# A change to a kernel

A Trainium2 kernel in raw Bass. Each change is traced through the code before it is run; then its result is given, and at the end why.

## The inputs

From the reference program:

~~~python
kernel_name = 'mk_perceiver_d1_seqx_r8_75bda9'
~~~

The reference program's inputs, by name, type and shape:

~~~text
x: float32 [16, 64, 128]
ctx_1024: float32 [16, 1601, 128]
L0_xattn_ln1_g: float32 [128]
L0_xattn_ln1_b: float32 [128]
L0_xattn_ln2_g: float32 [128]
L0_xattn_ln2_b: float32 [128]
L0_xattn_Wq: float32 [128, 1024]
L0_xattn_Wkv: float32 [128, 2048]
L0_xattn_Wo: float32 [1024, 128]
L0_attn_Wq: float32 [256, 128]
L0_attn_Wk: float32 [256, 128]
L0_attn_Wv: float32 [256, 128]
L0_attn_Wo: float32 [128, 256]
L0_attn_lq1: float32 [16, 8]
L0_attn_lk1: float32 [16, 8]
L0_attn_lq2: float32 [16, 8]
L0_attn_lk2: float32 [16, 8]
L0_attn_rms_scale: float32 [16]
L0_ffn_gate_w: float32 [8, 128]
L0_ffn_gate_b: float32 [8]
L0_ffn_expert_w: float32 [8, 128, 128]
L0_ffn_expert_b: float32 [8, 128]
~~~

## The kernel

This version passes the check below. Parts that the changes do not touch are left out, as marked.

~~~python
import concourse.bass as bass
from concourse import mybir
from contextlib import ExitStack
F32 = mybir.dt.float32
F16 = mybir.dt.float16
BF16 = mybir.dt.bfloat16
ALU = mybir.AluOpType
ACT = mybir.ActivationFunctionType
AX = mybir.AxisListType
B, NQ, D = 16, 64, 128
NCTX = 1601
H, DH = 16, 64
COLS = H * NQ
FULL = NCTX // 128
REST = NCTX - FULL * 128
TILES = FULL + 1
UNITS = TILES + 1
LAT = TILES
HALF = COLS // 2
# ... lines 20 to 25 left out
TB = 8
# ... lines 27 to 31 left out
    def plus(self, d):
        return Turn(self.off + d, self.i, self.step)
    def times(self, per, add=0):
# ... lines 35 to 38 left out
    def __init__(self, sem, per=1):
        self.sem, self.per = sem, per
    def upto(self, turn, k=0):
        return turn.times(self.per, k + 1)
MAXIMA = 32
# ... lines 44 to 74 left out
def perceiver(nc, x, ctx_in, ln1_g, ln1_b, ln2_g, ln2_b, Wq, Wkv, Wo, aWq, aWk, aWv, aWo,
              lq1, lk1, lq2, lk2, rms_scale, gate_w, gate_b, expert_w, expert_b, out):
    es = ExitStack()
    with es:
        def sb(name, shape, dt=F32):
            return es.enter_context(nc.sbuf_tensor(name, shape, dt))
        def sem(name, per=1):
            return Signal(es.enter_context(nc.semaphore(name)), per)
        ident = sb("ident", [128, 128])
# ... lines 84 to 87 left out
        rcol = sb("rcol", [128, 8])
# ... lines 89 to 103 left out
        o_sb = part(8192, 2048).rearrange("p (k n) -> p k n", k=2)
# ... lines 105 to 108 left out
        At = part(6144, 1024).rearrange("p (h m) -> p h m", m=64)
        AT = part(7168, 1024).rearrange("p (h n) -> p h n", n=128)
        prod = [part(8192 + 1024 * p, 1024).rearrange("p (e o) -> p e o", o=D) for p in range(2)]
# ... lines 112 to 136 left out
        srow = sb("srow", [1, COLS])
        attnT = sb("attnT", [128, B * NQ])
        st = sb("st", [128, 16, 6])
        sm = sb("sm", [128, 8, 16])
# ... lines 141 to 143 left out
        mhalf = sb("mhalf", [128, 16])
# ... lines 145 to 148 left out
        diag = xres[:].rearrange("p (k j) n -> p k j n", k=2)
        rb = hn[:].rearrange("p t d -> p (t d)")
# ... lines 151 to 169 left out
        o_hi = lT[:].bitcast(F16).rearrange("p (c n) -> p c n", c=2)
        o_lo = ew[:].rearrange("p e o -> p (e o)").bitcast(F16).rearrange("p (c n) -> p c n", c=2)
        eb = sb("eb", [NE, 128])
        S = es.enter_context(nc.psum_tensor("S", [128, 4, 512], F32))
        OA = es.enter_context(nc.psum_tensor("OA", [128, 2, 512], F32))
# ... lines 175 to 197 left out
        rstd_rdy = sem("rstd_rdy")
# ... lines 199 to 209 left out
        oa_free = sem("oa_free")
        pe_item = {k: sem("pe_" + k, n) for k, n in
                   (("q", 4), ("t", 4), ("m", MAXIMA), ("mt", 2), ("sr", 1), ("bc", 2), ("pj", 1))}
        q_hi_done = sem("q_hi_done", 4)
        free = {"q": sem("q_lo_done", 4), "t": sem("t_copied", 4), "m": sem("m_reduced", MAXIMA),
                "mt": sem("m_row", 2), "ol": sem("ol_copied", 2), "sr": sem("recip_done"),
                "bc": sem("rb_copied", 2), "pj": sem("pj_copied", 1)}
        diag_done = sem("diag_done", 2)
        o_normed = sem("o_normed", 2)
        o_hi_done = sem("o_hi_done", 2)
        o_split = sem("o_split", 2)
# ... lines 221 to 227 left out
        srow_done = sem("srow_done")
# ... lines 229 to 233 left out
        def load_raw(sp, turn):
            p = turn.off % 2
            b = turn.times(1)
            first = ctx_in[bass.ds(b, 1), 0:FULL * 128, :] if turn.i is not None else ctx_in[b:b + 1, 0:FULL * 128, :]
            last = ctx_in[bass.ds(b, 1), FULL * 128:NCTX, :] if turn.i is not None else ctx_in[b:b + 1, FULL * 128:NCTX, :]
            sp.dma_start(raw[p][:, 0:FULL, :],
                         first.rearrange("o (p t) d -> p (o t) d", t=FULL)).then_inc(ld_raw[p].sem, 16)
            sp.dma_start(raw[p][0:REST, FULL, :],
                         last.rearrange("o p d -> p (o d)")).then_inc(ld_raw[p].sem, 16)
# ... lines 243 to 250 left out
        def stats_combine(P, n, link, half=0.5, st=st, sm=sm):
            mean_e, var_e, mean_o, var_o = (st[0:P, 0:n, k] for k in (1, 2, 4, 5))
            c = lambda k: sm[0:P, k, 0:n]
            nc.vector.tensor_tensor(c(2), mean_e, mean_o, ALU.subtract)
            nc.vector.tensor_tensor(c(3), var_e, var_o, ALU.add)
            link(nc.vector.tensor_tensor(c(4), mean_e, mean_o, ALU.add))
            nc.vector.tensor_scalar(c(0), c(4), half, None, ALU.mult)
            link(nc.vector.tensor_tensor(c(5), c(2), c(2), ALU.mult))
            link(nc.vector.scalar_tensor_tensor(c(6), c(5), 32.0, c(3), ALU.mult, ALU.add))
            return nc.vector.tensor_scalar(c(7), c(6), 1.0 / D, EPS, ALU.mult, ALU.add)
        def bn(turn, t):
            r = rows_of(t)
            return nc.vector.bn_stats(stc[0:r, t, :], raw[turn.off % 2][0:r, t, :])
        def token_group(t, turn, g):
            if g < 3:
                return t[turn.off % 2][:, 4 * g:4 * g + 4, 1:D]
# ... lines 267 to 272 stand in the diff
        Vb = sb("Vb", [128, 2, 8, 32])
        amx = sb("amx", [128, 4, 4, 2])
        asum = sb("asum", [128, 4, 4, 2])
        arc = sb("arc", [128, 4, 4, 2])
        Ob = sb("Ob", [128, 256])
        Osq = sb("Osq", [128, 256])
        Oc = sb("Oc", [128, 256])
        oms = sb("oms", [128, 3, SH])
        OcT = sb("OcT", [128, 2, 128])
# ... lines 282 to 287 stand in the diff
            "x1t", "x1", "h", "ht", "hcopy",
# ... lines 289 to 295 stand in the diff
        lam_in, lam_exp = sem("lam_in"), sem("lam_exp")
        rms_rdy = sem("rms_rdy")
        LAST = Turn(B - 1)
        def carry(pool, turn, site):
            if turn.i is not None:
# ... lines 301 to 307 stand in the diff
            link(ins)
            stats_combine(128, n, link).then_inc(var_rdy.sem, 1)
            dve.wait_ge(rstd_rdy.sem, turn_no)
            for t in range(n):
                ins = nc.vector.tensor_scalar(hn[:, t, :], xres[:, t, :], sm[:, 0, t:t + 1], sm[:, 1, t:t + 1],
                                              ALU.subtract, ALU.mult)
            return ins
        def small_weights_vector(dve, link):
            dve.wait_ge(ld_a.sem, LD_A)
            for k in range(2):
                ins = nc.vector.tensor_tensor(lp[:, k, :], lv[:, 2 * k, :], lv[:, 2 * k + 1, :], ALU.mult)
            link(ins)
            nc.vector.tensor_reduce(lsum[:], lp[:].rearrange("p k (h d) -> p k h d", d=SD), AX.X, ALU.add)\
              .then_inc(lam_in.sem, 1)
            nc.vector.tensor_scalar(rmsc[:], rmsc[:], 1.0 - 0.8, None, ALU.mult).then_inc(rms_rdy.sem, 1)
# ... lines 323 to 326 left out
        def lambdas_vector(dve, link):
            dve.wait_ge(lam_exp.sem, 1)
            link(nc.vector.tensor_tensor(nlam[:], lexp[:, 1, :], lexp[:, 0, :], ALU.subtract))
            link(nc.vector.tensor_scalar(nlam[:], nlam[:], -0.8, None, ALU.add))
        def small_weights_tensor(pe, g):
# ... lines 332 to 336 left out
            if g < 3:
                for c in range(4):
                    ins = nc.tensor.transpose(w[:, 128 * c:128 * c + 128], wpad[:, g, c, :], ident[:])
            if g == 3:
                for c in range(2):
                    nc.tensor.transpose(w[:, 128 * c:128 * c + 128], wv_sb[:, c, :], ident[:])
                    ins = nc.tensor.transpose(w[:, 256 + 128 * c:384 + 128 * c], woa_sb[:, 128 * c:128 * c + 128],
                                              ident[:])
            if g == 4:
                ins = nc.tensor.transpose(w[:, 0:NE], gw_sb[:], ident[0:NE, 0:NE])
# ... lines 347 to 371 left out
        def wait(eng, name, turn):
            eng.wait_ge(ta[name].sem, ta[name].upto(turn))
        def first(turn):
            return turn.i is None and turn.off == 0
        def more(turn):
            return turn.i is not None or turn.off < TB - 1
        def bc(ap, n):
            return ap.unsqueeze(len(ap.shape)).to_broadcast(list(ap.shape) + [n])
        def tail_vector(dve):
# ... lines 381 to 388 left out
            link(nc.vector.tensor_tensor(xf, S[:, 0:2, :].rearrange("p a n -> p (a n)"), xf, ALU.add))
            layer_norm(dve, link, TB, 3).then_inc(ta["h"].sem, 1)
            def maxima(t):
                wait(dve, "scores", t)
                nc.vector.tensor_reduce(amx[:].rearrange("p g c a -> p (g c a)"),
                                        S[:].rearrange("p g (k m) -> p (g k) m", m=64), AX.X, ALU.max)\
                  .then_inc(ta["max"].sem, 1)
            def shift(t):
                wait(dve, "max", t)
                nc.vector.tensor_tensor(A[:].rearrange("p g c a m -> p (g c a) m"),
                                        S[:].rearrange("p g (k m) -> p (g k) m", m=64),
                                        bc(amx[:].rearrange("p g c a -> p (g c a)"), 64), ALU.subtract)\
                  .then_inc(ta["shifted"].sem, 1)
            def attention(t):
                wait(dve, "exp", t)
                nc.vector.tensor_reduce(asum[:].rearrange("p g c a -> p (g c a)"),
                                        E[:].rearrange("p g c a m -> p (g c a) m"), AX.X, ALU.add)\
                  .then_inc(ta["sums"].sem, 1)
                wait(dve, "sums", t)
                if not first(t):
                    wait(dve, "t2", t.plus(-1))
                nc.vector.reciprocal(arc[:], asum[:]).then_inc(ta["r"].sem, 1)
                wait(dve, "r", t)
                nc.vector.tensor_tensor(arc[:, :, :, 1], arc[:, :, :, 1], nlam[:].rearrange("p (c g) -> p g c", c=4),
                                        ALU.mult).then_inc(ta["r2"].sem, 1)
                nc.vector.tensor_tensor(t1[:], E[:, :, :, 0, :], bc(arc[:, :, :, 0], 64), ALU.mult)\
                  .then_inc(ta["t1"].sem, 1)
                wait(dve, "t1", t)
                wait(dve, "t2", t)
                if not first(t):
                    wait(dve, "at_t", t.plus(-1))
                nc.vector.tensor_tensor(At[:].rearrange("p (c g) m -> p g c m", c=4), t1[:], t2[:], ALU.add)\
                  .then_inc(ta["attn"].sem, 1)
            def mean_squares(t):
                wait(dve, "ob", t)
                nc.vector.tensor_tensor(Osq[:], Ob[:], Ob[:], ALU.mult).then_inc(ta["sq"].sem, 1)
                wait(dve, "sq", t)
                nc.vector.tensor_reduce(oms[:, 0, :], Osq[:].rearrange("p (h d) -> p h d", h=SH), AX.X, ALU.add)\
                  .then_inc(ta["ms"].sem, 1)
                wait(dve, "ms", t)
                nc.vector.tensor_scalar(oms[:, 1, :], oms[:, 0, :], 1.0 / (2 * SD), EPS, ALU.mult, ALU.add)\
                  .then_inc(ta["ms2"].sem, 1)
            def group_norm(t):
                wait(dve, "ms3", t)
                if not first(t):
                    wait(dve, "oct_t", t.plus(-1))
                nc.vector.tensor_tensor(Oc[:].rearrange("p (h d) -> p h d", h=SH),
                                        Ob[:].rearrange("p (h d) -> p h d", h=SH), bc(oms[:, 2, :], 2 * SD),
                                        ALU.mult).then_inc(ta["oc"].sem, 1)
            def residual(t):
                wait(dve, "proj_o", t)
                nc.vector.tensor_tensor(tile_of(xres, t), W[1][:, 256:384], tile_of(xres, t), ALU.add)\
                  .then_inc(ta["x2"].sem, 1)
# ... lines 442 to 457 stand in the diff
            with dve.Fori(0, TB - 3) as i:
                middle(Turn(2, i, 1))
            t = Turn(TB - 1)
            middle(t, following=False)
            residual(t.plus(-1))
            mean_squares(t)
            group_norm(t)
            residual(t)
            wait(dve, "x2", t)
            layer_norm(dve, link, TB, 4).then_inc(ta["h2"].sem, 1)
            L = lambda k: lg[:, k, :, :]
            rk = rank[:].unsqueeze(1).to_broadcast([128, TB, NE])
            wait(dve, "logits", Turn(0))
            link(nc.vector.tensor_tensor(L(0), W[0][:, 0:64].rearrange("p (t e) -> p t e", t=TB),
                                         gbias[:].unsqueeze(1).to_broadcast([128, TB, NE]), ALU.add))
            def largest(src, dst, tmp, mxi, m2i):
                link(nc.vector.tensor_reduce(g1[:, mxi, :], src, AX.X, ALU.max))
                link(nc.vector.tensor_tensor(tmp, src, bc(g1[:, mxi, :], NE), ALU.is_equal))
                link(nc.vector.tensor_tensor(tmp, tmp, rk, ALU.mult))
                link(nc.vector.tensor_reduce(g1[:, m2i, :], tmp, AX.X, ALU.max))
                link(nc.vector.tensor_tensor(dst, tmp, bc(g1[:, m2i, :], NE), ALU.is_equal))
            largest(L(0), L(1), L(2), 0, 1)
            nc.vector.tensor_tensor(L(8), L(0), bc(g1[:, 0, :], NE), ALU.subtract).then_inc(ta["gexp_in"].sem, 1)
            link(nc.vector.scalar_tensor_tensor(L(3), L(1), -3e38, L(0), ALU.mult, ALU.add))
            largest(L(3), L(4), L(2), 2, 1)
            link(nc.vector.tensor_tensor(L(5), L(1), L(4), ALU.add))
            wait(dve, "gexp", Turn(0))
            link(nc.vector.tensor_tensor(L(6), L(9), L(5), ALU.mult))
            link(nc.vector.tensor_reduce(g1[:, 3, :], L(6), AX.X, ALU.add))
            link(nc.vector.reciprocal(g1[:, 2, :], g1[:, 3, :]))
            link(nc.vector.tensor_tensor(L(7), L(6), bc(g1[:, 2, :], NE), ALU.mult))
# ... lines 489 to 499 stand in the diff
                if not first(t):
                    wait(pool, "projv", t.plus(-1))
                src = tile_cols(hT, t).rearrange("p (j n) -> p j n", j=2)
                carry(pool, t, 0 + 0)
                nc.gpsimd.tensor_copy(hTd[:, :, 0, :], src)
                nc.gpsimd.tensor_copy(hTd[:, :, 1, :], src).then_inc(ta["hd"].sem, 1)
            def second_map(t):
                wait(pool, "r2", t)
                nc.gpsimd.tensor_tensor(t2[:], E[:, :, :, 1, :], bc(arc[:, :, :, 1], 64), ALU.mult)\
                  .then_inc(ta["t2"].sem, 1)
            def inverse_rms(t):
                wait(pool, "ms2", t)
                nc.gpsimd.tensor_tensor(oms[:, 2, :], oms[:, 1, :], mhalf[:], ALU.pow).then_inc(ta["ms3"].sem, 1)
# ... lines 513 to 520 left out
            with pool.Fori(0, TB - 2) as i:
                middle(Turn(1, i, 1))
            t = Turn(TB - 1)
            second_map(t)
            inverse_rms(t.plus(-1))
# ... lines 526 to 534 stand in the diff
                    n += 1
                    pool.wait_ge(tail_pool.sem, n)
                pool.wait_ge(ex_b.sem, t + 1)
                nc.gpsimd.tensor_tensor(xb[:, t, :], xb[:, t, :], pr[:, 0, :], ALU.add).then_inc(ex_add.sem, 1)
        def tail_scalar(act):
# ... lines 540 to 546 left out
            def values(t):
                wait(act, "projv", t)
                if first(t):
# ... lines 550 to 552 left out
                nc.scalar.copy(Vb[64:128, :, :, 16:32], v[64:128, :, :, 16:32]).then_inc(ta["vb"].sem, 1)
            def exp(t):
                wait(act, "shifted", t)
                if not first(t):
# ... lines 557 to 564 left out
            def outputs(t):
                wait(act, "pv", t)
                if not first(t):
                    wait(act, "oc", t.plus(-1))
                nc.scalar.copy(Ob[:], W[0][:, 0:256]).then_inc(ta["ob"].sem, 1)
            def columns_out(t):
                wait(act, "oct_t", t)
                nc.scalar.copy(OcT[:].rearrange("p c n -> p (c n)"), W[1][:, 0:256]).then_inc(ta["oct"].sem, 1)
            queries_keys(Turn(0))
            values(Turn(0))
            queries_keys(Turn(1))
# ... lines 576 to 588 stand in the diff
            with act.Fori(0, TB - 3) as i:
                middle(Turn(1, i, 1))
            middle(Turn(TB - 2), next_but_one=False)
            middle(Turn(TB - 1), following=False, next_but_one=False)
            columns_out(Turn(TB - 1))
# ... lines 594 to 599 left out
        def tail_tensor(pe):
            mm = nc.tensor.matmul
            pe.wait_ge(free["pj"].sem, free["pj"].upto(LAST))
            pe.wait_ge(lo_done.sem, lo_done.upto(LAST, LAT))
            for t in range(TB):
                ins = nc.tensor.transpose(S[:, t // 4, 128 * (t % 4):128 * (t % 4) + 128],
                                          attnT[:, 128 * t:128 * t + 128], ident[:])
            ins.then_inc(ta["x1t"].sem, 1)
            wait(pe, "h", Turn(0))
            for t in range(TB):
                ins = nc.tensor.transpose(S[:, 2 + t // 4, 128 * (t % 4):128 * (t % 4) + 128], hn[:, t, :], ident[:])
            ins.then_inc(ta["ht"].sem, 1)
            def project(t):
                if first(t):
                    pe.wait_ge(free["bc"].sem, free["bc"].upto(LAST, 1))
# ... lines 615 to 624 stand in the diff
                ins.then_inc(ta["projqk"].sem, 1)
            def project_values(t):
                wait(pe, "hd", t)
                if first(t):
                    wait(pe, "qk", t)
                for j in range(2):
                    ins = mm(OA[:, 0, 256 * j:256 * j + 256], hTd[:, j, :, :].rearrange("p a n -> p (a n)"), wvaT[:],
                             start=True, stop=True)
                ins.then_inc(ta["projv"].sem, 1)
            def self_scores(t):
                if not first(t):
                    wait(pe, "shifted", t.plus(-1))
                wait(pe, "qk", t)
                for c in range(4):
                    for j in range(2):
                        for g in range(4):
                            r = slice(32 * g, 32 * g + 32)
                            mm(S[64 * j:64 * j + 64, g, 128 * c:128 * c + 128], identb[:, 64 * j:64 * j + 64],
                               mask[:].unsqueeze(1).to_broadcast([128, 2, NQ]), start=True, stop=False)
                            ins = mm(S[64 * j:64 * j + 64, g, 128 * c:128 * c + 128], Qs[r, c, 64 * j:64 * j + 64],
                                     Ks[r, c, j, :, :].rearrange("p a m -> p (a m)"), start=False, stop=True,
                                     tile_position=(32 * g, 64 * j))
                ins.then_inc(ta["scores"].sem, 1)
            def transpose_attention(t):
                wait(pe, "attn", t)
                for h in range(8):
                    ins = nc.tensor.transpose(OA[:, h // 4, 128 * (h % 4):128 * (h % 4) + 128],
                                              At[:, 2 * h:2 * h + 2, :].rearrange("p a m -> p (a m)"), ident[:])
                ins.then_inc(ta["at_t"].sem, 1)
            def weigh_values(t):
                wait(pe, "at", t)
                wait(pe, "vb", t)
                for j in range(2):
                    for h in range(8):
                        ins = mm(W[0][64 * j:64 * j + 64, 32 * h:32 * h + 32], AT[:, h, 64 * j:64 * j + 64],
                                 Vb[:, j, h, :], start=True, stop=True)
                ins.then_inc(ta["pv"].sem, 1)
            def transpose_outputs(t):
                wait(pe, "oc", t)
                for c in range(2):
                    ins = nc.tensor.transpose(W[1][:, 128 * c:128 * c + 128], Oc[:, 128 * c:128 * c + 128], ident[:])
                ins.then_inc(ta["oct_t"].sem, 1)
            def project_out(t):
                wait(pe, "oct", t)
                if not first(t):
                    wait(pe, "x2", t.plus(-1))
                for c in range(2):
                    ins = mm(W[1][:, 256:384], OcT[:, c, :], woaT[:, c, :], start=(c == 0), stop=(c == 1))
                ins.then_inc(ta["proj_o"].sem, 1)
            project(Turn(0))
            self_scores(Turn(0))
            project_values(Turn(0))
            project(Turn(1))
            def middle(t, last=True, following=True, next_but_one=True):
# ... lines 679 to 689 stand in the diff
                    project_out(t.plus(-1))
            middle(Turn(0), last=False)
            with pe.Fori(0, TB - 3) as i:
                middle(Turn(1, i, 1))
            middle(Turn(TB - 2), next_but_one=False)
            t = Turn(TB - 1)
            middle(t, following=False, next_but_one=False)
# ... lines 697 to 699 left out
            for t in range(TB):
                ins = nc.tensor.transpose(S[:, t // 4, 128 * (t % 4):128 * (t % 4) + 128], hn[:, t, :], ident[:])
            ins.then_inc(ta["h2t"].sem, 1)
            wait(pe, "h2copy", Turn(0))
            wait(pe, "x2", Turn(TB - 1))
            for t in range(TB):
                ins = mm(W[0][:, NE * t:NE * t + NE], hT[:, 128 * t:128 * t + 128], gwT[:], start=True, stop=True)
            ins.then_inc(ta["logits"].sem, 1)
            def experts(t):
                if t >= 2:
                    pe.wait_ge(ex_prod.sem, t - 1)
                for c in range(2):
                    mm(S[:, 2 * (t % 2) + c, :], hT[:, 128 * t:128 * t + 128],
                       ew[:, 4 * c:4 * c + 4, :].rearrange("p e o -> p (e o)"), start=True, stop=True)
            def expert_bias(t):
                if t >= 2:
                    pe.wait_ge(ex_b.sem, t - 1)
                mm(W[t % 2][:, 0:128], gT[:, 128 * t:128 * t + 128], eb[:], start=True, stop=True)\
                    .then_inc(ex_mm.sem, 1)
# ... lines 719 to 722 left out
            for t in range(TB):
                ins = nc.tensor.transpose(OA[0:NE, t // 4, 128 * (t % 4):128 * (t % 4) + 128], lg[:, 8, t, :], ident[:])
# ... lines 725 to 728 left out
            for t in range(2, TB):
# ... lines 730 to 733 left out
        def _(sp):
            with nc.allow_non_contiguous_dma(reason="columns of gains and biases"):
                for k, v in enumerate((ln1_g, ln1_b, ln2_g, ln2_b)):
                    sp.dma_start(gb[:, k:k + 1], v.rearrange("(p o) -> p o", o=1)).then_inc(ld_gb.sem, 16)
                for k, v in enumerate((ln1_g, ln2_g)):
                    sp.dma_start(g0row[0:1, k, :], v[0:1].rearrange("(o n) -> o n", o=1)).then_inc(ld_gb.sem, 16)
            sp.dma_start(lx[:], x.rearrange("b q d -> q b d")).then_inc(ld_x.sem, 16)
            sp.dma_start(wq_sb[:], Wq).then_inc(ld_w.sem, 16)
            sp.dma_start(wkv_sb[:], Wkv).then_inc(ld_w.sem, 16)
            sp.dma_start(wo_sb[:], Wo.rearrange("(n p) d -> p n d", p=128)).then_inc(ld_w.sem, 16)
            load_raw(sp, Turn(0))
            load_raw(sp, Turn(1))
            sp.wait_ge(padded.sem, 1)
            for j in range(4):
                for kind, wt, r0, r1 in ((0, aWq, 0, 16), (1, aWk, 0, 8), (2, aWk, 8, 16)):
                    src = wt.rearrange("(c j k) d -> j k c d", c=4, j=4)[j, r0:r1]
                    sp.dma_start(wpad[32 * j + r0:32 * j + r1, kind, :, :], src).then_inc(ld_a.sem, 16)
            sp.dma_start(wv_sb[:], aWv.rearrange("(c p) d -> p c d", p=128)).then_inc(ld_a.sem, 16)
            sp.dma_start(woa_sb[:], aWo).then_inc(ld_a.sem, 16)
            for k, v in enumerate((lq1, lk1, lq2, lk2)):
                sp.dma_start(lv[:, k, :], v.rearrange("h (o d) -> o (h d)", o=1).to_broadcast([128, 128]))\
                  .then_inc(ld_a.sem, 16)
            with nc.allow_non_contiguous_dma(reason="one scale per row"):
                for h in range(8):
                    sp.dma_start(rmsc[16 * h:16 * h + 16, :], rms_scale.rearrange("(p o) -> p o", o=1))\
                      .then_inc(ld_a.sem, 16)
            sp.dma_start(gw_sb[:], gate_w).then_inc(ld_a.sem, 16)
            sp.dma_start(gbias[:], gate_b.rearrange("(o e) -> o e", o=1).to_broadcast([128, NE])).then_inc(ld_a.sem, 16)
            sp.dma_start(eb[:], expert_b).then_inc(ld_a.sem, 16)
            with sp.Fori(0, B // 2 - 1) as i:
                for off in (2, 3):
                    n = Turn(off, i)
                    sp.wait_ge(split.sem, split.upto(n.plus(-2), GROUPS - 1))
                    load_raw(sp, n)
            sp.wait_ge(pe_item["bc"].sem, pe_item["bc"].upto(LAST, 1))
            sp.dma_start(xres[:], x.rearrange("(t j) q d -> (j q) t d", j=2)).then_inc(ld_res.sem, 16)
# ... lines 770 to 776 stand in the diff
        def _(dve):
            chain = [0]
            def link(ins):
                chain[0] += 1
                ins.then_inc(dve_link.sem, 1)
                dve.wait_ge(dve_link.sem, chain[0])
            def statistics(turn, u):
# ... lines 784 to 789 left out
                if u == 3:
# ... lines 791 to 796 left out
                    last = stats_combine(128, TILES, step, half=-0.5, st=stc, sm=smc)
                    last.then_inc(stats_ok.sem, 1)
# ... lines 799 to 812 left out
            for k in range(2):
                ins = nc.vector.tensor_scalar(fold[:, k, :], ident[:], gb[:, 2 * k:2 * k + 1], None, ALU.mult)
            link(ins)
            for k in range(2):
                ins = nc.vector.tensor_scalar(fold[0:1, k, :], ones[0:1, :], g0row[0:1, k, :], -1.0, ALU.mult, ALU.mult)
# ... lines 818 to 822 left out
            for rnd in range(2):
                for b in range(B):
                    ins = nc.vector.bn_stats(st[0:NQ, b, :], lx[:, b, :])
                link(ins)
                stats_combine(NQ, B, link).then_inc(var_rdy.sem, 1)
# ... lines 828 to 830 left out
                if rnd == 1:
                    dve.wait_ge(ev_w.sem, FOLDS)
                    nc.vector.tensor_reduce(amax[:, 0:1], wvT[:].rearrange("p n c -> p (n c)"), AX.X, ALU.max,
                                            apply_absolute_value=True)
                    nc.vector.tensor_reduce(amax[:, 1:2], wo_sb[:].rearrange("p n c -> p (n c)"), AX.X, ALU.max,
                                            apply_absolute_value=True).then_inc(amax_rdy.sem, 1)
                dve.wait_ge(rstd_rdy.sem, rnd + 1)
                for b in range(B):
                    ins = nc.vector.tensor_scalar(lx[:, b, :], lx[:, b, :], sm[0:NQ, 0, b:b + 1],
                                                  sm[0:NQ, 1, b:b + 1], ALU.subtract, ALU.mult)
# ... lines 841 to 843 left out
            link(nc.vector.tensor_tensor(wscale[:, 1:2], amax[:, 3:4], amax[:, 4:5], ALU.mult))
            link(nc.vector.tensor_scalar(wscale[:, 1:2], wscale[:, 1:2], 1e-30, DH / WMAX, ALU.max, ALU.mult))
# ... lines 846 to 860 left out
            nc.vector.tensor_tensor(lT_lo[:], lT[:], lT_hi[:], ALU.subtract).then_inc(lat_lo.sem, 1)
# ... lines 862 to 864 left out
            for k in range(2):
                dve.wait_ge(g_hi_rdy.sem, k + 1)
                h = slice(8 * k, 8 * k + 8)
                nc.vector.scalar_tensor_tensor(G_lo[:, h].rearrange("p h c -> p (h c)"),
                                               G[:, h].rearrange("p h c -> p (h c)"), sigma[:, 1:2],
                                               G_hi[:, h].rearrange("p h c -> p (h c)"), ALU.mult, ALU.subtract)\
# ... lines 871 to 873 left out
            nc.vector.tensor_tensor(lk_lo[:], lx[:], lk_hi[:], ALU.subtract).then_inc(lat_lo.sem, 1)
            def queries_low(turn, c):
                dve.wait_ge(q_hi_done.sem, q_hi_done.upto(turn, c))
                cols = slice(c * HALF, (c + 1) * HALF)
                p = turn.off % 2
                nc.vector.tensor_tensor(q_lo[p][:, cols], W[BANK[("q", c)]][:], q_hi[p][:, cols], ALU.subtract)\
                  .then_inc(free["q"].sem, 1)
            def maxima(turn, n):
# ... lines 882 to 886 left out
                nc.vector.tensor_reduce(mx[:, r, c:c + 1], W[BANK[("m", n)]][:, 0:width], AX.X, ALU.max)\
                  .then_inc(free["m"].sem, 1)
                if n == MAXIMA - 1:
                    dve.wait_ge(free["m"].sem, free["m"].upto(turn, n))
                    if not (turn.i is None and turn.off == 0):
                        dve.wait_ge(pe_item["mt"].sem, pe_item["mt"].upto(turn.plus(-1), 1))
                    nc.vector.tensor_reduce(m16[:], mx[:], AX.X, ALU.max, negate=True).then_inc(m16_done.sem, 1)
            def low_part(turn, u):
# ... lines 895 to 897 left out
                nc.vector.tensor_tensor(p_lo[k][0:r, :], src, p_hi[k][0:r, :], ALU.subtract)\
                  .then_inc(lo_done.sem, 1)
            def reciprocals(turn):
                dve.wait_ge(pe_item["sr"].sem, pe_item["sr"].upto(turn))
                nc.vector.reciprocal(rcol[:], W[BANK[("sr", 0)]][:, 0:8]).then_inc(free["sr"].sem, 1)
            def slot(b, prep=True, post=True, stats=True):
                nxt = b.plus(1)
                for u in range(UNITS):
                    if stats:
                        statistics(b.plus(2), u)
                    for kind, k in PLAN[u][0] + PLAN[u][1]:
                        if kind == "q" and prep:
                            queries_low(nxt, k)
                        if kind == "m" and prep:
                            maxima(nxt, k)
                        if kind == "sr" and post:
# ... lines 914 to 918 left out
            for early, late in PLAN:
                for kind, k in early + late:
                    if kind == "q":
                        queries_low(Turn(0), k)
                    if (kind, k) == ("t", 3):
# ... lines 924 to 926 left out
                    if kind == "m":
                        maxima(Turn(0), k)
                        if k in WO_AFTER:
                            h = WO_AFTER[k]
                            dve.wait_ge(ev_w.sem, FOLDS + H + h + 1)
                            nc.vector.scalar_tensor_tensor(WO_lo[:, h, :], wo_banks[h % 4], wscale[:, 0:1],
                                                           WO_hi[:, h, :], ALU.mult, ALU.subtract)\
                              .then_inc(wo_lo_done.sem, 1)
            lambdas_vector(dve, link)
            slot(Turn(0), post=False)
            with dve.Fori(0, B // 2 - 2) as i:
                slot(Turn(1, i))
                slot(Turn(2, i))
# ... lines 940 to 946 stand in the diff
            nc.gpsimd.memset(wpad[:].rearrange("p a b c -> p (a b c)"), 0.0).then_inc(padded.sem, 1)
            nc.gpsimd.memset(sm[:].rearrange("p a b -> p (a b)"), 1.0)
            nc.gpsimd.memset(mhalf[:], -0.5)
            nc.gpsimd.memset(carrier[:], 0.0)
            nc.gpsimd.memset(mask[:], 0.0).then_inc(pool_link.sem, 1)
            nc.gpsimd.memset(ident[:], 0.0).then_inc(pool_link.sem, 1)
            pool.wait_ge(pool_link.sem, 2)
            nc.gpsimd.affine_select(out=ident[:], in_=ident[:], compare_op=ALU.not_equal, fill=1.0, base=0,
                                    pattern=[[-1, 128]], channel_multiplier=1).then_inc(consts.sem, 1)
            pool.wait_ge(consts.sem, 1)
            nc.gpsimd.tensor_copy(identb[:], ident[:])
            nc.gpsimd.tensor_copy(ident16[:], ident[:]).then_inc(consts.sem, 1)
# ... lines 959 to 969 left out
            def inverse_deviation_ctx(turn):
                pool.wait_ge(stats_ok.sem, stats_ok.upto(turn))
                nc.gpsimd.tensor_tensor(smc[:, 1, :], smc[:, 7, :], mhalf[:, 0:TILES], ALU.pow)\
                  .then_inc(rstd_step.sem, 1)
                pool.wait_ge(rstd_step.sem, rstd_step.upto(turn))
                nc.gpsimd.tensor_tensor(smc[:, 2, :], smc[:, 0, :], smc[:, 1, :], ALU.mult)\
                  .then_inc(rstd_ctx.sem, 1)
            def split_tokens(turn):
                for g in range(GROUPS):
                    lo, hi, f = token_group(xk_lo, turn, g), token_group(xk_hi, turn, g), token_group(raw, turn, g)
                    pool.wait_ge(split_hi.sem, split_hi.upto(turn, g))
                    nc.gpsimd.tensor_tensor(lo, f, hi, ALU.subtract).then_inc(split.sem, 1)
# ... lines 982 to 996 left out
            def current_k(turn):
                p = turn.off % 2
                if not (turn.i is None and turn.off < 2):
                    pool.wait_ge(pv_done.sem, pv_done.upto(turn.plus(-2), LAT))
# ... lines 1001 to 1042 stand in the diff
            for k, (c0, c1) in enumerate(((0, 2), (2, 3))):
                pool.wait_ge(amax_rdy.sem, k + 1)
                nc.gpsimd.partition_all_reduce(amax[:, 3 + c0:3 + c1], amax[:, c0:c1], 128, bass.bass_isa.ReduceOp.max)\
                  .then_inc(amax_all.sem, 1)
            pool.wait_ge(lat_lo.sem, 1)
# ... lines 1048 to 1052 left out
            slot(Turn(0), post=False)
            with pool.Fori(0, B // 2 - 2) as i:
                slot(Turn(1, i))
                slot(Turn(2, i))
# ... lines 1057 to 1066 stand in the diff
            for n in range(FOLDS + H):
                act.wait_ge(pe_w.sem, n + 1)
                if n < FOLDS:
                    hp, kind = n // 3, n % 3
                    dst = (wqT[:, hp, :], wkT[:, hp, :], wvT[:, hp, :])[kind]
                    ins = nc.scalar.copy(dst, fold_bank(n)[:, 128:256] if kind == 0 else fold_bank(n))
# ... lines 1073 to 1089 left out
            for k in range(2):
                h = slice(8 * k, 8 * k + 8)
                nc.scalar.activation(G_hi[:, h].rearrange("p h c -> p (h c)"), G[:, h].rearrange("p h c -> p (h c)"),
                                     ACT.Copy, scale=sigma[:, 1:2]).then_inc(g_hi_rdy.sem, 1)
            def reciprocals_out(turn, k):
                act.wait_ge(pe_item["bc"].sem, pe_item["bc"].upto(turn, k))
                nc.scalar.copy(rb[:, k * HALF:(k + 1) * HALF], W[BANK[("bc", k)]][:]).then_inc(free["bc"].sem, 1)
            def outputs_high(turn, k):
                act.wait_ge(o_normed.sem, o_normed.upto(turn, k))
                cols = slice(k * HALF, (k + 1) * HALF)
                nc.scalar.copy(o_hi[:, :, cols], o_sb[:, :, cols]).then_inc(o_hi_done.sem, 1)
            def queries_high(turn, c):
                act.wait_ge(pe_item["q"].sem, pe_item["q"].upto(turn, c))
                p = turn.off % 2
                nc.scalar.copy(q_hi[p][:, c * HALF:(c + 1) * HALF], W[BANK[("q", c)]][:]).then_inc(q_hi_done.sem, 1)
            def transposed(turn, g):
# ... lines 1106 to 1109 left out
                nc.scalar.copy(xT_lo[p][:, 512 * g:512 * g + w], src[:, 512:512 + w]).then_inc(free["t"].sem, 1)
            def shift_row(turn, k):
                act.wait_ge(pe_item["mt"].sem, pe_item["mt"].upto(turn, k))
                nc.scalar.copy(q_hi[turn.off % 2][0:1, k * HALF:(k + 1) * HALF], W[BANK[("mt", k)]][0:1, :])\
                  .then_inc(free["mt"].sem, 1)
# ... lines 1115 to 1122 left out
            def outputs(turn):
                act.wait_ge(pv_done.sem, pv_done.upto(turn, TILES - 1))
                nc.scalar.copy(o_sb[:, 0, :], OA[:].rearrange("p a n -> p (a n)")).then_inc(oa_free.sem, 1)
            def latent_outputs(turn):
                act.wait_ge(pv_done.sem, pv_done.upto(turn, LAT))
                for k in range(2):
                    nc.scalar.copy(o_sb[:, 1, k * HALF:(k + 1) * HALF], W[BANK[("ol", k)]][:])\
                      .then_inc(free["ol"].sem, 1)
            def projected(turn):
# ... lines 1132 to 1134 left out
                nc.scalar.activation(dst, W[BANK[("pj", 0)]][:, 0:NQ], ACT.Copy, scale=wscale[:, 1:2])\
                  .then_inc(free["pj"].sem, 1)
            def side_item(item, nxt, old, prep, post):
                kind, k = item
# ... lines 1139 to 1193 left out
        def _(pe):
            mm = nc.tensor.matmul
            pe.wait_ge(folded.sem, 1)
            pe.wait_ge(ld_w.sem, 48)
            for n in range(FOLDS):
                hp, kind = n // 3, n % 3
# ... lines 1200 to 1205 left out
            for n in range(FOLDS, FOLDS + H):
# ... lines 1207 to 1209 left out
                mm(fold_bank(n), wqT[r, h // 2, :], wkT[r, h // 2, :], start=True, stop=True).then_inc(pe_w.sem, 1)
# ... lines 1211 to 1226 left out
            def bank_free(item, turn):
                bank = BANK[item]
                if bank in last_user:
                    (kind, k), t = last_user[bank]
                    pe.wait_ge(free[kind].sem, free[kind].upto(t, k))
                last_user[bank] = (item, turn)
            def side_item(item, turn):
                kind, k = item
# ... lines 1235 to 1252 left out
                if kind == "m":
# ... lines 1254 to 1256 left out
                    if M_ORDER[k] in ((0, 0), (0, 1), (0, 2), (0, 3)):
                        pe.wait_ge(free["t"].sem, free["t"].upto(turn, c))
# ... lines 1259 to 1270 left out
                if kind == "sr":
                    pe.wait_ge(srow_done.sem, srow_done.upto(turn))
                    for j in range(8):
                        ins = mm(w[:, j:j + 1], srow[:, 128 * j:128 * j + 128], oscale[:], start=True, stop=True)
                if kind == "bc":
                    pe.wait_ge(diag_done.sem, diag_done.upto(turn, k))
                    ins = mm(w[:], ones[:], diag[:, k].rearrange("p j n -> p (j n)"), start=True, stop=True)
                if kind == "pj":
                    pe.wait_ge(o_split.sem, o_split.upto(turn, 1))
# ... lines 1280 to 1286 left out
                ins.then_inc(pe_item[kind].sem, 1)
            def scores(turn, u):
# ... lines 1289 to 1291 left out
                if u == 0:
                    pe.wait_ge(free["mt"].sem, free["mt"].upto(turn, 1))
                    pe.wait_ge(free["q"].sem, free["q"].upto(turn, 3))
# ... lines 1295 to 1298 left out
                cols = [slice(qc + HALF * k, qc + HALF * k + HALF) for k in range(2)]
# ... lines 1300 to 1310 left out
            def weigh(turn, u):
                p, r, kb = turn.off % 2, rows_of(u), pbuf(turn, u)
                pe.wait_ge(lo_done.sem, lo_done.upto(turn, u))
                if u == 0 and not (turn.i is None and turn.off == 0):
                    pe.wait_ge(oa_free.sem, oa_free.upto(turn.plus(-1)))
                if u < LAT:
                    hi, lo, first, last = xk_hi[p][0:r, u, :], xk_lo[p][0:r, u, :], u == 0, u == TILES - 1
                    dst = [OA[:, k, :] for k in range(2)]
                else:
                    pe.wait_ge(curk.sem, curk.upto(turn))
                    hi, lo, first, last = ck_hi[p][:], ck_lo[p][:], True, True
# ... lines 1322 to 1325 left out
                cols = [slice(HALF * k, HALF * k + HALF) for k in range(2)]
# ... lines 1327 to 1391 left out
        args.append(nc.dram_tensor(name, a.shape, mybir.dt.from_np(a.dtype), kind="ExternalInput").ap())
# ... lines 1393 to 1395 left out
~~~

## The check

Each version is built for the chip and then run in the instruction-level simulator with its race detector on. The run must end, and the outputs must be finite and agree with the reference within bounds. A version can fail by a data race, a semaphore race, a deadlock, NaN or inf, wrong values, a read of memory that it has not written, or a refusal by the build. The simulator fills memory that was never written with NaN and refuses most reads of bytes that still belong to an earlier tile.

## Change 1, to the kernel above

~~~diff
--- before.py
+++ after.py
@@ -267,6 +267,29 @@
             return t[turn.off % 2][0:REST, FULL:TILES, 1:D]
         def raw_loaded(turn):
             return (turn.i * 32 if turn.i is not None else 0) + 32 * (turn.off // 2) + 32
+        def denominators(eng, vec, turn):
+            eng.wait_ge(oa_free.sem, oa_free.upto(turn))
+            eng.wait_ge(free["ol"].sem, free["ol"].upto(turn, 1))
+            vec.tensor_tensor(srow[:], o_sb[0:1, 0, :], o_sb[0:1, 1, :], ALU.add).then_inc(srow_done.sem, 1)
+        def diagonals(eng, vec, turn):
+            eng.wait_ge(free["sr"].sem, free["sr"].upto(turn))
+            for k in range(2):
+                vec.tensor_tensor(diag[:, k], ident[:].unsqueeze(1).to_broadcast([128, 4, 128]),
+                                        rcol[:, 4 * k:4 * k + 4].unsqueeze(2).to_broadcast([128, 4, 128]),
+                                        ALU.mult).then_inc(diag_done.sem, 1)
+        def normalise_outputs(eng, vec, turn):
+            for k in range(2):
+                cols = slice(k * HALF, (k + 1) * HALF)
+                eng.wait_ge(free["bc"].sem, free["bc"].upto(turn, k))
+                vec.tensor_tensor(o_sb[:, 0, cols], o_sb[:, 0, cols], rb[:, cols], ALU.mult)
+                vec.tensor_tensor(o_sb[:, 1, cols], o_sb[:, 1, cols], rb[:, cols], ALU.mult)\
+                  .then_inc(o_normed.sem, 1)
+        def outputs_low(eng, vec, turn):
+            for k in range(2):
+                cols = slice(k * HALF, (k + 1) * HALF)
+                eng.wait_ge(o_hi_done.sem, o_hi_done.upto(turn, k))
+                vec.tensor_tensor(o_lo[:, :, cols], o_sb[:, :, cols], o_hi[:, :, cols], ALU.subtract)\
+                  .then_inc(o_split.sem, 1)
         hTd = sb("hTd", [128, 2, 2, 64])
         Qs = sb("Qs", [128, 4, 128])
         Ks = sb("Ks", [128, 4, 2, 2, 64])
@@ -282,6 +305,7 @@
         lg = sb("lg", [128, 10, TB, NE])
         g1 = sb("g1", [128, 4, TB])
         rank = sb("rank", [128, NE])
+        esum = At[:].rearrange("p h m -> p (h m)")[:, 0:D]
         gT = AT[:].rearrange("p h n -> p (h n)")[0:NE, :]
         xb = attnT[:].rearrange("p (t d) -> p t d", d=D)
         ta = {n: sem("ta_" + n) for n in (
@@ -289,7 +313,8 @@
             "hd", "projqk", "projv", "q", "qk", "vb", "scores", "max", "shifted", "exp", "r", "r2",
             "t1", "t2", "sums", "attn", "at_t", "at", "pv", "ob", "sq", "ms", "ms2", "ms3", "oc", "oct_t", "oct", "proj_o",
             "x2", "h2", "h2t", "h2copy", "logits", "gexp_in", "gexp", "gates", "gates_t", "gt")}
-        ex_mm, ex_prod, ex_b, ex_add, ex_out = (sem("ex_" + n) for n in ("mm", "prod", "xb", "add", "out"))
+        ex_mm, ex_prod, ex_b, ex_sum, ex_add, ex_odd, ex_out = (
+            sem("ex_" + n) for n in ("mm", "prod", "xb", "sum", "add", "odd", "out"))
         tail_dve = sem("tail_dve")
         tail_pool = sem("tail_pool")
         wt_t, wt_c = sem("wt_t"), sem("wt_c")
@@ -301,7 +326,8 @@
                 nc.gpsimd.tensor_tensor(carrier[:, site:site + 1], carrier[:, 14:15], carrier[:, 15:16], ALU.mult)
         def inverse_deviation(pool, n):
             pool.wait_ge(var_rdy.sem, n + 1)
-            nc.gpsimd.tensor_tensor(sm[:, 1, :], sm[:, 7, :], mhalf[:], ALU.pow).then_inc(rstd_rdy.sem, 1)
+            w = B if n < 2 else TB
+            nc.gpsimd.tensor_tensor(sm[:, 1, 0:w], sm[:, 7, 0:w], mhalf[:, 0:w], ALU.pow).then_inc(rstd_rdy.sem, 1)
         def layer_norm(dve, link, n, turn_no):
             for t in range(n):
                 ins = nc.vector.bn_stats(st[:, t, :], xres[:, t, :])
@@ -442,16 +468,15 @@
             maxima(Turn(0))
             shift(Turn(0))
             def middle(t, last_but_one=True, last=True, following=True):
+                if last:
+                    mean_squares(t.plus(-1))
+                attention(t)
                 if last_but_one:
                     residual(t.plus(-2))
                 if last:
-                    mean_squares(t.plus(-1))
-                attention(t)
+                    group_norm(t.plus(-1))
                 if following:
                     maxima(t.plus(1))
-                if last:
-                    group_norm(t.plus(-1))
-                if following:
                     shift(t.plus(1))
             middle(Turn(0), last_but_one=False, last=False)
             middle(Turn(1), last_but_one=False)
@@ -489,11 +514,17 @@
             nc.vector.tensor_copy(L(8), L(7)).then_inc(ta["gates"].sem, 1)
             for t in range(TB):
                 dve.wait_ge(ex_mm.sem, t + 1)
-                if t >= 2:
-                    dve.wait_ge(ex_add.sem, t - 1)
+                if t >= 2 and t % 2 == 0:
+                    dve.wait_ge(ex_add.sem, t // 2)
                 nc.vector.tensor_tensor(prod[t % 2][:], S[:, 2 * (t % 2):2 * (t % 2) + 2, :].rearrange(
                     "p a (e o) -> p (a e) o", o=D), bc(lg[:, 7, t, :], D), ALU.mult).then_inc(ex_prod.sem, 1)
                 nc.vector.tensor_tensor(xb[:, t, :], W[t % 2][:, 0:128], xres[:, t, :], ALU.add).then_inc(ex_b.sem, 1)
+                if t % 2 == 1:
+                    dve.wait_ge(ex_prod.sem, t + 1)
+                    nc.vector.tensor_reduce(esum[:], prod[1][:].rearrange("p e o -> p o e"), AX.X, ALU.add)\
+                      .then_inc(ex_sum.sem, 1)
+                    dve.wait_ge(ex_sum.sem, t // 2 + 1)
+                    nc.vector.tensor_tensor(xb[:, t, :], xb[:, t, :], esum[:], ALU.add).then_inc(ex_odd.sem, 1)
         def tail_gpsimd(pool):
             def columns(t):
                 wait(pool, "hcopy", Turn(0))
@@ -526,9 +557,9 @@
             inverse_rms(t)
             inverse_deviation(pool, 3)
             n = 0
-            for t in range(TB):
+            for t in range(0, TB, 2):
                 pool.wait_ge(ex_prod.sem, t + 1)
-                pr = prod[t % 2]
+                pr = prod[0]
                 for m in (4, 2, 1):
                     nc.gpsimd.tensor_tensor(pr[:, 0:m, :], pr[:, 0:m, :], pr[:, m:2 * m, :], ALU.add)\
                       .then_inc(tail_pool.sem, 1)
@@ -576,13 +607,13 @@
             exp(Turn(0))
             def middle(t, last=True, following=True, next_but_one=True):
                 weights(t)
+                if last:
+                    columns_out(t.plus(-1))
                 if following:
                     exp(t.plus(1))
                 outputs(t)
                 if following:
                     values(t.plus(1))
-                if last:
-                    columns_out(t.plus(-1))
                 if next_but_one:
                     queries_keys(t.plus(2))
             middle(Turn(0), last=False)
@@ -615,10 +646,11 @@
                     wait(pe, "hcopy", t)
                 else:
                     wait(pe, "qk", t.plus(-1))
-                    wait(pe, "vb", t.plus(-1))
                     if t.i is not None or t.off >= 2:
                         wait(pe, "ob", t.plus(-2))
                 for kind, dst in ((1, OA[:, 1, :]), (2, W[0][:]), (0, OA[:, 0, :])):
+                    if kind == 0 and not first(t):
+                        wait(pe, "vb", t.plus(-1))
                     for c in range(4):
                         ins = mm(dst[:, 128 * c:128 * c + 128], wpadT[:, kind, c, :], tile_cols(hT, t),
                                  start=True, stop=True)
@@ -679,11 +711,11 @@
                 if following:
                     self_scores(t.plus(1))
                 transpose_attention(t)
+                if last:
+                    transpose_outputs(t.plus(-1))
                 weigh_values(t)
                 if following:
                     project_values(t.plus(1))
-                if last:
-                    transpose_outputs(t.plus(-1))
                 if next_but_one:
                     project(t.plus(2))
                 if last:
@@ -770,7 +802,8 @@
             sp.wait_ge(free["pj"].sem, free["pj"].upto(LAST))
             sp.dma_start(ew[:], expert_w.rearrange("e d o -> d e o")).then_inc(ld_ew.sem, 16)
             for t in range(TB):
-                sp.wait_ge(ex_add.sem, t + 1)
+                done = ex_odd if t % 2 else ex_add
+                sp.wait_ge(done.sem, t // 2 + 1)
                 sp.dma_start(out[2 * t:2 * t + 2].rearrange("j q d -> (j q) d"), xb[:, t, :]).then_inc(ex_out.sem, 16)
             sp.wait_ge(ex_out.sem, 16 * TB)
         @block.vector
@@ -940,7 +973,11 @@
             slot(Turn(B - 3))
             slot(Turn(B - 2), stats=False)
             slot(Turn(B - 1), prep=False, stats=False)
+            denominators(dve, nc.vector, LAST)
             reciprocals(LAST)
+            diagonals(dve, nc.vector, LAST)
+            normalise_outputs(dve, nc.vector, LAST)
+            outputs_low(dve, nc.vector, LAST)
             tail_vector(dve)
         @block.gpsimd
         def _(pool):
@@ -1001,42 +1038,19 @@
                 carry(pool, turn, 8 + turn.off % 2)
                 nc.gpsimd.tensor_copy(ck_hi[p][:], at_batch(lk_hi, turn))
                 nc.gpsimd.tensor_copy(ck_lo[p][:], at_batch(lk_lo, turn)).then_inc(curk.sem, 1)
-            def denominators(turn):
-                pool.wait_ge(oa_free.sem, oa_free.upto(turn))
-                pool.wait_ge(free["ol"].sem, free["ol"].upto(turn, 1))
-                nc.gpsimd.tensor_tensor(srow[:], o_sb[0:1, 0, :], o_sb[0:1, 1, :], ALU.add).then_inc(srow_done.sem, 1)
-            def diagonals(turn):
-                pool.wait_ge(free["sr"].sem, free["sr"].upto(turn))
-                for k in range(2):
-                    nc.gpsimd.tensor_tensor(diag[:, k], ident[:].unsqueeze(1).to_broadcast([128, 4, 128]),
-                                            rcol[:, 4 * k:4 * k + 4].unsqueeze(2).to_broadcast([128, 4, 128]),
-                                            ALU.mult).then_inc(diag_done.sem, 1)
-            def normalise_outputs(turn):
-                for k in range(2):
-                    cols = slice(k * HALF, (k + 1) * HALF)
-                    pool.wait_ge(free["bc"].sem, free["bc"].upto(turn, k))
-                    nc.gpsimd.tensor_tensor(o_sb[:, 0, cols], o_sb[:, 0, cols], rb[:, cols], ALU.mult)
-                    nc.gpsimd.tensor_tensor(o_sb[:, 1, cols], o_sb[:, 1, cols], rb[:, cols], ALU.mult)\
-                      .then_inc(o_normed.sem, 1)
-            def outputs_low(turn):
-                for k in range(2):
-                    cols = slice(k * HALF, (k + 1) * HALF)
-                    pool.wait_ge(o_hi_done.sem, o_hi_done.upto(turn, k))
-                    nc.gpsimd.tensor_tensor(o_lo[:, :, cols], o_sb[:, :, cols], o_hi[:, :, cols], ALU.subtract)\
-                      .then_inc(o_split.sem, 1)
             def slot(b, prep=True, post=True, stats=True):
                 if prep:
                     current_T(b.plus(1))
                     split_tokens(b.plus(1))
                     current_k(b.plus(1))
                 if post:
-                    denominators(b.plus(-1))
+                    denominators(pool, nc.gpsimd, b.plus(-1))
                 if stats:
                     inverse_deviation_ctx(b.plus(2))
                 if post:
-                    diagonals(b.plus(-1))
-                    normalise_outputs(b.plus(-1))
-                    outputs_low(b.plus(-1))
+                    diagonals(pool, nc.gpsimd, b.plus(-1))
+                    normalise_outputs(pool, nc.gpsimd, b.plus(-1))
+                    outputs_low(pool, nc.gpsimd, b.plus(-1))
             inverse_deviation(pool, 0)
             inverse_deviation_ctx(Turn(0))
             inverse_deviation(pool, 1)
@@ -1057,10 +1071,6 @@
             slot(Turn(B - 3))
             slot(Turn(B - 2), stats=False)
             slot(Turn(B - 1), prep=False, stats=False)
-            denominators(LAST)
-            diagonals(LAST)
-            normalise_outputs(LAST)
-            outputs_low(LAST)
             tail_gpsimd(pool)
         @block.scalar
         def _(act):
~~~

### Trace

1. Hunks, in order.
   - `denominators`, `diagonals`, `normalise_outputs`, `outputs_low` become helpers taking an engine. They touch srow, diag (xres), o_sb, rb (hn), o_lo (ew) and srow_done, diag_done, o_normed, o_split.
   - `esum` is a view of At's first 128 columns. New semaphores are ex_sum and ex_odd.
   - `inverse_deviation` is narrowed to 16 or 8 columns of sm.
   - DVE `middle` is reordered: mean_squares(t-1), attention(t), residual(t-2), group_norm(t-1), maxima, shift.
   - Odd expert sums move to DVE (prod[1], esum, xb). Pool keeps the even ones.
   - ACT `middle`: columns_out(t-1) moves from after values(t+1) to before exp(t+1).
   - PE `project`: the vb wait moves to just before kind 0, which writes OA[:,0].
   - PE `middle`: transpose_outputs(t-1) moves ahead of weigh_values(t).
   - SP waits ex_odd or ex_add. The four LAST helpers run on DVE, and Pool drops them.

2. LAST on DVE: do two engines' increments of one semaphore mix? For srow_done, Pool's increment for turn 14 precedes PE's sr(14). DVE's `reciprocals(14)` in its last slot waits pe_item sr(14), and denominators(LAST) comes after that in DVE order. For diag_done, `free["sr"].upto(LAST)` needs PE's sr(LAST), which is behind PE's bc(14) waits on diag_done. o_normed(LAST) follows ACT's rb copies for LAST, which come after ACT's outputs_high(14). o_split(LAST) follows PE work issued after pj(14)'s wait. Each chain reaches Pool's last increment, as far as the printed helpers show.

3. Does DVE deadlock or read early there? denominators waits oa_free and ol, and the chain then runs: srow_done, PE sr, rcol, diag, PE bc, ACT rb, o_sb, ACT o_hi, o_lo, PE pj. rcol is guarded by `eng.wait_ge(free["sr"].sem, ...)`, rb by bc, o_hi by o_hi_done. The first of the two o_sb products has no increment, but DVE is strict FIFO per the Trainium skill's TensorE page, and the second product's increment follows it. All operands are in SBUF and start at partition 0, so the quadrant hazard does not arise. Closed.

4. `inverse_deviation`: n is 0, 1 (w=16) and 2, 3 (w=8). layer_norm reads `sm[:, 1, t:t + 1]` for t<8 only. Closed.

5. Experts. t=0: prod[0]; Pool sums it and increments ex_add to 1. t=1: prod[1], xb[1], wait ex_prod>=2, reduce to esum, wait ex_sum>=1, add, ex_odd=1. t=2: wait ex_add>=1 before prod[0] is rewritten. t=6: wait 3. t=7: ex_prod 8, ex_sum 4, ex_odd 4. SP waits t//2+1: ex_add 1..4 and ex_odd 1..4. tail_pool's n reaches 12, three per even t. Is prod[1] overwritten at t=3 while being reduced? `dve.wait_ge(ex_sum.sem, t // 2 + 1)` closed that at t=1. Is esum rewritten at t=3 before its reader ends? ex_prod>=4 comes from a later DVE instruction. xb's earlier add precedes the reduce in the FIFO. The last PE read of At is at_t(7), far ahead of x2(7), which DVE waits on. Shapes are [128,128] throughout. Closed.

6. DVE `middle` for cycles, at t=3. mean_squares(2) needs ob(2), from ACT middle(2). attention(3) needs exp(3), also ACT middle(2). residual(1) needs proj_o(1), at the end of PE middle(2), which needs oct(1) and x2(0), both earlier. group_norm(2) needs ms3(2), which follows ms2(2) and Pool's inverse_rms. The Pool middle body is left out, so its position there is not judged. PE transpose_outputs(2) then waits oc(2), ACT columns_out(2) waits oct_t(2), and ACT outputs(3) waits oc(2). No cycle among the printed waits.

7. Bank W[1]: transpose_outputs(t-1) writes columns 0:256 while residual(t-2) reads 256:384 of the same bank. Ordered? DVE runs residual(t-2) before group_norm(t-1), whose oc increment PE waits on. Closed. OcT is rewritten after oct_t(t-1), which PE issues after project_out(t-2). Closed.

8. The narrowed vb wait in `project(t)`. OA[:,1] was last read by queries_keys(t-1) (qk wait) or weights(t-2), whose `at` weigh_values waited for. W[0] is guarded by ob(t-2) and qk(t-1). OA[:,0] gets vb(t-1) before kind 0. For project(1), vb(0) is still waited. Closed.

9. Who else overwrites OA[:,0] after `values(t)` has read it? transpose_attention(t) writes `OA[:, h // 4, ...]`, bank 0 for h=0..3, and its only wait is `wait(pe, "attn", t)`. For t<=6, project(t+1) in PE middle(t-1) has already waited vb(t). For t=7 there is no project(8): middle(6) has next_but_one=False. What orders values(7) before transpose_attention(7)?

10. PE after project_values(7) in middle(6): project is skipped, project_out(5) waits oct(5) and x2(4). In middle(7), self_scores is skipped and transpose_attention(7) waits attn(7). vb(7) is waited only in weigh_values(7), after the write.
    - Old code: ACT middle(6) ran weights(6), exp(7), outputs(6), values(7), columns_out(5). So oct(5) came after values(7) in ACT's strict FIFO, and project_out(5)'s wait implied vb(7).
    - New code: weights(6), columns_out(5), exp(7), outputs(6), values(7). oct(5) now comes before values(7), and the implied order is lost.

11. Does attn(7) supply it? DVE middle(7): mean_squares(6) waits ob(6), from outputs(6), which is ahead of values(7) in ACT. attention(7) waits exp(7), also ahead; sums, r, t1; t2(6) and t2(7) from Pool's second_map, which waits r2; and at_t(6). Earlier DVE waits are scores(7), proj_o(4), ms3(5), oct_t(4). None follows values(7). Pool's printed columns waits projv, not vb. So vb(7) is ordered by nothing before PE's write.
    The lines 550 to 552 with v's definition are left out, but `values` waits projv, and project_values writes only `OA[:, 0, ...]`, so v reads that bank.

12. Consequence: ACT's copies from OA bank 0 into Vb for turn 7 and PE's transposes of attention 7 into the same bank are unordered. In time ACT probably finishes first, as DVE has several large operations between exp(7) and attn(7), so values may come out right. The Trainium skill's PSUM page makes ScalarE read against TensorE write on one bank a collision, and a race detector following semaphores would report the pair.

13. Weighing: the expert split, the LAST move and the reordered DVE body close. The one open place is OA[:,0] at the last turn, lost by moving columns_out. It holds on every schedule as a missing order, though the physical overlap is only possible. The forecast is a data race, with some chance that the detector sees only true overlap.

Verdict before the run: it fails with a data race (chance of passing: 20 in 100).

### Result

The version failed with a data race.

~~~text
PsumBankConflict: PSUM bank conflict (core 0): PE WRITE(OA) and the earlier Activation READ(OA) both use PSUM bank 4, partitions 0-31, and nothing orders them: the earlier instruction is Activation instruction #1142 and engine PE is only synchronized with Activation instructions through #1141.
Prior Instruction I-3094 : ACT TensorCopy wait:S[ta_projv]>=8 out=[dt.float32@Vb_set:[[512, 64], [32, 16], [1, 16]]] in=[dt.float32@OA_set:[[1024, 64], [32, 16], [1, 16]]] 
Current Instruction I-7234 :  PE Matmult wait:S[ta_attn]>=8 out=[dt.float32@OA_set:[[1024, 128], [1, 128]]] in=[dt.float32@ident_set:[[128, 128], [1, 128]], dt.float32@region_set+6144:[[10240, 128], [1, 128]]] start_tensor_calc=True stop_tensor_calc=True is_transpose=True tile_size=(128, 128) tile_position=(0, 0) 
~~~

## Trying a fix

Steps 9 to 11 found this fault. Activation instruction #1142, waiting `ta_projv` >= 8, is a Vb copy of values(7); the PE write, waiting `ta_attn` >= 8, is transpose_attention(7) into OA's first bank, PSUM bank 4. PE needs vb(t) before that write.

~~~diff
--- before.py
+++ after.py
@@ -680,4 +680,5 @@
             def transpose_attention(t):
                 wait(pe, "attn", t)
+                wait(pe, "vb", t)
                 for h in range(8):
                     ins = nc.tensor.transpose(OA[:, h // 4, 128 * (h % 4):128 * (h % 4) + 128],
~~~

The vb(7) increment sits on the last copy of values(7), so all of its reads of OA precede the transposes. No cycle arises: values(7) needs only projv(7) and earlier Activation work, and for earlier turns project(t+1) already waited vb(t); at turn 0 values(0) runs before exp(0). The remaining risk is a second fault hidden behind this one, such as another order that columns_out used to supply or a left-out Pool line. Chance of passing: 84 in 100.

The patched version passed the check.

The pass confirms that waiting vb(7) before the transposes supplies the missing order; it was not run on a chip. It cures the fault and keeps the change. Only the last turn's possible overlap of ACT's Vb copies with PE's transposes is given up, and the later vb wait in `weigh_values` is now redundant. "`values(7)` needs only `projv(7)` and earlier Activation work" partly guesses at left-out lines 550 to 552.

## Why change 1 failed

Deciding rule: two engines on one PSUM bank and quadrant need an order. It comes from the message and the Trainium skill's PSUM page, which says a real overlap raises `PSUM_COLLISION` with wrong data. Before the change, `project_out(5)`'s wait for `oct(5)` gave PE that order, because ACT ran `values(7)` first. Several DVE operations lie between `ob(6)` and `attn(7)`, so overlap on a chip is possible but unlikely (not run).

The trace in hindsight. Steps 9 to 11 decided it. One side remark is false: step 5, "Shapes are [128,128] throughout"; each `prod` buffer is [128, 8, 128], while `esum` and the `xb` slice are [128,128]. Its counts of 12, 8, 4 and 4 hold. Step 9 is loose at t = 0: `project(1)` is called before the first `middle`, not in one; the wait for `vb(0)` that it gives still holds. The doubt in step 13, whether the detector sees only true overlap, is settled: it reports a missing order. Step 2 rested on left-out lines for `reciprocals` in `slot`, step 8 on the unprinted body of `weights`, and step 6 on the left-out Pool `middle`. The patched version's pass leaves those three unrefuted in the simulator.

To carry over. When a step is moved ahead of others on an in-order queue, list every wait on its semaphore and check which earlier work that wait silently covered, especially on the last trip, where a skipped call such as `project` removes the usual wait.
